# A change to a kernel

A Trainium2 kernel in raw Bass. Each change is traced through the code before it is run; then its result is given, and at the end why.

## The inputs

From the reference program:

~~~python
kernel_name = 'mk_decoder_postln_d1_seqx_r8_d3d1ed'
~~~

The reference program's inputs, by name, type and shape:

~~~text
x: float32 [64, 64, 256]
ctx_2048: float32 [64, 64, 256]
L0_attn_qkv_w: float32 [768, 256]
L0_attn_qkv_b: float32 [768]
L0_attn_out_w: float32 [256, 256]
L0_attn_out_b: float32 [256]
L0_attn_alibi_slopes: float32 [16]
L0_xattn_Wh: float32 [2, 128, 128]
L0_xattn_wg_w: float32 [256, 256]
L0_xattn_wo_w: float32 [256, 256]
L0_xattn_gn_gamma: float32 [256]
L0_xattn_gn_beta: float32 [256]
L0_ffn_gate_w: float32 [64, 256]
L0_ffn_experts_w1: float32 [64, 176, 256]
L0_ffn_experts_w2: float32 [64, 256, 176]
L0_ffn_shared_gate_up: float32 [704, 256]
L0_ffn_shared_down: float32 [256, 352]
~~~

## The kernel

This version passes the check below. Parts that the changes do not touch are left out, as marked.

~~~python
from contextlib import ExitStack
import math
import numpy as np
import concourse.bass as bass
from concourse import mybir
F32 = mybir.dt.float32
BF16 = mybir.dt.bfloat16
I32 = mybir.dt.int32
U32 = mybir.dt.uint32
ACT = mybir.ActivationFunctionType
ALU = mybir.AluOpType
AX = mybir.AxisListType.X
P = 128
B, S, D = 64, 64, 256
T = B * S
NT = T // P
H, HD = 16, 16
VD = HD + 1
RH = 2
E, I, K = 64, 176, 6
IC = I // 2
SH = 2 * I
SC = 3
SE = (0, P, SH - P)
BLOCKS = T * K // P + E
FILL = 4
BW = BLOCKS + 8
WS = 4
ROW = D + 2 * K
NOWHERE = 1 << 20
SPARE = BLOCKS - 1
HUGE = 3e38
CHOSEN = 1 << 16
ORD = NT + 1
ORDER = [8 * m + 2 * g + par for g in range(4) for m in range(2) for par in range(2)]
LN_EPS, GN_EPS = 1e-5, 1e-3
PAGE = ("need", "start", "filled", "beyond", "taken", "base", "place", "moved", "top")
PER_TILE = {"pt_ready": 2, "pt_evac": 2, "w_copied": 4, "h_ready": 2, "page_steps": len(PAGE)}
IM = 128
IR = I - IM
IQ = 64
UW = 2 * (IM + IQ) + 2 * D
QUAD_CREDIT = {"ux_evac": 4, "silu_done": 5, "y_evac": 6}
CREDIT = 6
def decoder_layer(nc, a, out):
    listd = nc.dram_tensor("expert_rows", ((BLOCKS + 1) * P, ROW), F32, kind="Internal").ap()
    yd = nc.dram_tensor("expert_results", (T * K, D), F32, kind="Internal").ap()
    with ExitStack() as ctx:
        def sb(name, shape, dt=F32):
            return ctx.enter_context(nc.sbuf_tensor(name, shape, dt))
        sems = {}
        def sem(name):
            if name not in sems:
                sems[name] = ctx.enter_context(nc.semaphore(name))
            return sems[name]
        def ev(name, t):
            n = PER_TILE.get(name, 1)
            return sem(name), (t + 1 + CREDIT) * n
        def paged(step, t):
            return sem("page_steps"), (t + CREDIT) * len(PAGE) + PAGE.index(step) + 1
        def clipped(name, t):
            return ev(name, min(t, NT - 1) if isinstance(t, int) else t)
        def half(name, t, h):
            return sem(name), (t + CREDIT) * 2 + h + 1
        def credit(eng, *names):
            for name in names:
                eng.sem_inc(sem(name), QUAD_CREDIT.get(name, CREDIT) * PER_TILE.get(name, 1))
        def tiles(eng, lags, ways=2):
            deep = -(-max(l for l, _ in lags) // ways) * ways
            for s in range(deep):
                for l, f in lags:
                    if s - l >= 0:
                        f((s - l) // ways, (s - l) % ways)
            with eng.Fori(0, (NT - deep) // ways) as i:
                for r in range(ways):
                    for l, f in lags:
                        f(i + (deep + r - l) // ways, (r - l) % ways)
            for s in range(NT, NT + deep):
                for l, f in lags:
                    if 0 <= s - l < NT:
                        f((s - l) // ways, (s - l) % ways)
        def expert_of(group, v):
            return (group & (E - 1)) + ((group >> (4 + 2 * v)) & 3) if v else group & (E - 1)
        def quad(name, q):
            return sem(name), q + 1 + QUAD_CREDIT[name]
        def quads(eng, lags, looked_up=(), table=None, per=1, top=1 << 12):
            deep = 4
            looped = eng.value_load(looped_n[0:1, 0:1], min_val=T * K // P // 8 - deep // 2, max_val=BLOCKS // 8 - deep // 2)
            def words_of(q):
                return [eng.value_load(table[0:1, bass.ds(q * per + v, 1)], min_val=0, max_val=top - 1) for v in range(per)]
            def run(k_of, wanted, words=None, then=None):
                for s in range(2):
                    word = words[s] if words else None
                    for n, (l, f) in enumerate(lags):
                        if wanted(s - l):
                            k, u = k_of(s - l), (s - l) % 2
                            if f in looked_up:
                                if word is None:
                                    word = words_of(2 * k + u)
                                f(k, u, *word)
                            else:
                                f(k, u)
                        if n == 0 and then is not None:
                            then(s)
            for g in range(deep // 2):
                run(lambda x: (x + 2 * g) // 2, lambda x: x + 2 * g >= 0)
            if looked_up:
                first_q = deep - max(l for l, f in lags if f in looked_up)
                ahead = []
                for n in range(2 * per):
                    reg = eng.alloc_register()
                    ahead.append(reg)
                    eng.reg_load(reg, table[0:1, first_q * per + n:first_q * per + n + 1])
            with eng.Fori(0, looped) as i:
                if looked_up:
                    words = [[eng.snap(ahead[r * per + v], min_val=0, max_val=top - 1) for v in range(per)] for r in range(2)]
                    def load_ahead(s):
                        for n in range(s * per, (s + 1) * per):
                            eng.reg_load(ahead[n], table[0:1, bass.ds(i * (2 * per) + (first_q + 2) * per + n, 1)])
                    run(lambda x: i + (deep + x) // 2, lambda x: True, words, load_ahead)
                else:
                    run(lambda x: i + (deep + x) // 2, lambda x: True)
            for g in range(deep // 2):
                run(lambda x: looped + (deep + x + 2 * g) // 2, lambda x: x + 2 * g < 0)
        consts = {}
        def const(name, src, shape, dt=F32):
            consts[name] = (sb("c_" + name, shape, dt), src)
            return consts[name][0]
        first_consts = ("ident", "wht", "wqkv", "bqk", "bv", "kpar", "rel", "causal", "slopes", "wout", "bout",
                        "tri_f")
        kc = "(c p) n -> p c n"
        ident = const("ident", a["ident"], [P, P])
        wqkv = const("wqkv", a["wqkv_t"].rearrange(kc, p=P), [P, 2, 3 * D])
        bqk = const("bqk", a["b_qk"], [P, 4])
        bv = const("bv", a["b_v"], [P, 2])
        kpar = const("kpar", a["k_parity"], [P, 2])
        rel = const("rel", a["rel"], [P, S])
        causal = const("causal", a["causal"], [P, S])
        slopes = const("slopes", a["slopes"], [P, H])
        wout = const("wout", a["wout_t"].rearrange(kc, p=P), [P, 2, D])
        bout = const("bout", a["b_out"], [P, D])
        wht = const("wht", a["wh_t"].rearrange("h e d -> e h d"), [P, RH, P])
# ... lines 143 to 150 left out
        tri_f = const("tri_f", a["tri"], [P, P])
# ... lines 152 to 156 left out
        sdn = sb("c_sdn", [P, SC, D])
        tri = sb("tri", [P, P], BF16)
        ones = sb("ones", [P, P], BF16)
        bqs = sb("bqs", [P, 2])
        m2 = sb("m2", [P, RH, P])
# ... lines 162 to 169 left out
        def part(shape):
            n = math.prod(shape)
            flat = arena[:, taken[0]:taken[0] + n]
            taken[0] += n
            names = "abc"[:len(shape)]
            return flat.rearrange(f"p ({' '.join(names)}) -> p {' '.join(names)}", **dict(zip(names[1:], shape[1:])))
# ... lines 176 to 202 left out
        adiag = sb("adiag", [P, RH, S])
# ... lines 204 to 222 left out
        fill, after, offset, need, jump, base, place, current = (
            sb(n, [P, E]) for n in ("fill", "after", "offset", "need", "jump", "base", "place", "current"))
# ... lines 225 to 254 left out
        def carve(count, n):
            i = x_used[0]
            x_used[0] += count * n
            return arena[:, i:i + count * n].rearrange("p (b n) -> p b n", b=count)
# ... lines 259 to 271 left out
        psum = ctx.enter_context(nc.psum_tensor("psum", [P, 8, 512], F32))
        def bank(i, n=2):
            return psum[:, i, 0:n * P].rearrange("p (c n) -> p c n", c=n)
# ... lines 275 to 279 left out
        ps_v, ps_ot = bank(7, 4)[:, 0:2, :], bank(7, 4)[:, 2:4, :]
# ... lines 281 to 294 left out
        def rows(t):
            return bass.ds(t * P, P)
        def slot(buf, t):
            names = "bcd"[:len(buf.shape) - 2]
            spaced = " ".join(names)
            return buf[:, bass.ds(t, 1)].rearrange(f"p a {spaced} -> p (a {names[0]}) {' '.join(names[1:])}")
        def load(eng, dst, src, name):
            eng.dma_start(dst, src).then_inc(sem(name), 16)
        def ld(name, k, u, n=1):
            return sem(f"{name}{u}"), 16 * n * (k + 1)
        def stored(name, k, u):
            return sem(f"{name}{u}"), 16 * (k + 1)
        def prime(eng, *names):
            for name in names:
                n = primed[0]
                primed[0] += 1
                eng.dma_start(junk[0:1, n:n + 1], a["ident"][0:1, n:n + 1]).then_inc(sem(name), 16)
        def two(stage):
            return lambda k, u: stage(2 * k + u // 2, u % 2)
        primed = [0]
        n_first, n_late = 16 * len(first_consts), 16 * (len(consts) - len(first_consts) + 2)
        def settle(eng):
            eng.sem_inc(sem("waits_passed"), 1)
        @block.sync
        def _(sp):
            for name in first_consts:
                sp.dma_start(consts[name][0][:], consts[name][1]).then_inc(sem("first_consts"), 16)
            for t in range(2):
                load(sp, xt[t][:], a["x_t"][:, t * P:(t + 1) * P].rearrange("(c p) n -> p c n", p=P), f"xt_ld{t}")
            prime(sp, "out_st0", "out_st1", "out_st2", "out_st3")
            sp.wait_ge(sem("zeroed"), 5)
            def load_a(k, u):
                t = 2 * k + u
                sp.wait_ge(*ev("xnb_done", t - 2))
                load(sp, xn[u][:], a["x"][rows(2 * k + u), :], f"xn_ld{u}")
            def fill(k, u):
                for i in range(2):
                    sp.dma_start(listd[bass.ds((2 * (2 * k + u) + i) * FILL * P, FILL * P), :]
                                 .rearrange("(h p) n -> p h n", p=P), zeros[:]).then_inc(sem("filled"), 16)
            def load_b(k, u):
                t = 2 * k + u
                sp.wait_ge(*ev("a_added", t - 2))
                load(sp, cbt[u][:], a["ctx_t"][:, bass.ds(t * P, P)].rearrange("(c p) n -> p c n", p=P), f"cbt_ld{u}")
            tiles(sp, [(0, load_a), (0, fill), (6, load_b)])
            def load_c(k, u):
                t = 4 * k + u
                sp.wait_ge(*ev("zw_ready", t - 4))
                load(sp, cn[u][:], a["ctx"][rows(t), :], f"cn_ld{u}")
            tiles(sp, [(0, load_c)], ways=4)
            sp.wait_ge(*ev("zw_ready", NT - 1))
            def load_weights(e, i):
                sp.dma_start(ring[:, i, :], a["w_experts"][bass.ds(e, 1)].rearrange("a p n -> (a p) n"))\
                  .then_inc(sem("w_ld"), 16)
            for i in range(WS):
                if i:
                    sp.wait_ge(sem("w_ld"), 16 * i)
                load_weights(i, i)
            sp.wait_ge(sem("tables"), 1)
            with sp.Fori(1, E // WS) as k:
                for i in range(WS):
                    e = WS * k + i
                    done = sp.value_load(first[0:1, bass.ds(e - WS + 1, 1)], min_val=0, max_val=BLOCKS)
                    sp.wait_ge(sem("w_ld"), 16 * e)
                    settle(sp)
                    sp.wait_ge(sem("w_copied"), done + 4 * CREDIT)
                    settle(sp)
                    load_weights(e, i)
            units = sp.value_load(units_n[0:1, 0:1], min_val=T * K // P // 8, max_val=BLOCKS // 8)
            for u in range(2):
                sp.wait_ge(sem(f"y_out{u}"), units * 64 + 16)
                settle(sp)
            def load_e(k, u):
                t = 4 * k + u
                sp.wait_ge(*ev("ln3_sum", t - 4))
                load(sp, y6[u].rearrange("p k n -> p (k n)"),
                     yd.rearrange("(t k) n -> t (k n)", k=K)[rows(t), :], f"y6_ld{u}")
            tiles(sp, [(0, load_e)], ways=4)
        @block.tensor
        def _(pe):
            credit(pe, "qk_ready", "v_ready", "s_ready", "pt_ready", "o_ready", "ot_ready", "r_ready",
                   "xbt_ready", "mxt_ready", "a_added", "zw_ready", "co_ready", "ct_ready",
                   "cr_ready", "x2t_ready", "lg_ready", "gu_ready", "rank_ready", "sd_ready",
                   "ux_ready", "h_ready", "y_ready")
            pe.wait_ge(sem("first_consts"), n_first)
            for h in range(RH):
                m = pe.matmul(ps_ot[:, h, :], wht[:, h, :], wht[:, h, :], start=True, stop=True)
            m.then_inc(sem("m2_ready"), 1)
            pe.wait_ge(sem("m2_done"), 1)
            def project_v(k, u):
                t = 2 * k + u
                pe.wait_ge(*ld("xt_ld", k, u))
                pe.wait_ge(*ev("v_evac", t - 1))
                pe.wait_ge(*ev("ot_evac", t - 3))
                for b in range(2):
                    for c in range(2):
                        for par in range(2):
                            col = 2 * D + par * P
                            q = pe.matmul(ps_v[par * S:(par + 1) * S, b, :], xt[u][:, c, b * S:(b + 1) * S],
                                          wqkv[:, c, col:col + P], start=c == 0, stop=c == 1)
                q.then_inc(sem("v_ready"), 1)
# ... lines 395 to 404 left out
            def prob_transpose(h):
                def stage(k, u):
                    t = 2 * k + u
                    if h == 0:
                        pe.wait_ge(*ev("exp_done", t))
                    pe.wait_ge(*half("pt_evac", t + h - 1, 1 - h))
                    for g in range(4):
                        g2 = 4 * h + g
                        q = pe.transpose(ps_pt[:, g, :], prob[u][:, 2 * g2:2 * g2 + 2, :]
                                         .rearrange("p a s -> p (a s)"), ident[:])
                    q.then_inc(sem("pt_ready"), 1)
                return stage
# ... lines 417 to 440 left out
            def out_transpose(k, u):
                t = 2 * k + u
                pe.wait_ge(*ev("o_norm", t))
                pe.wait_ge(*clipped("v_evac", t + 2))
                for c in range(2):
                    q = pe.transpose(ps_ot[:, c, :], on[u][:, c * P:(c + 1) * P], ident[:])
                q.then_inc(sem("ot_ready"), 1)
# ... lines 448 to 464 left out
                    q = pe.transpose(ps_bt[:, c, :], xb[u][:, c * P:(c + 1) * P], ident[:])
                q.then_inc(sem("xbt_ready"), 1)
            def b_mix(k, u):
                t = 2 * k + u
                pe.wait_ge(*ev("xbt_evac", t))
                pe.wait_ge(*ev("mxt_evac", t - 1))
                for h in range(RH):
                    q = pe.matmul(ps_bm[:, h, :], m2[:, h, :], slot(xtall, t)[:, h, :], start=True, stop=True)
                q.then_inc(sem("mxt_ready"), 1)
            def b_scores(k, u):
                t = 2 * k + u
                pe.wait_ge(*ev("mxt_evac", t))
                pe.wait_ge(*ld("cbt_ld", k, u))
# ... lines 478 to 486 left out
            pe.wait_ge(*ev("ln1_sum", NT - 1))
            pe.wait_ge(sem("late_consts"), n_late)
            pe.wait_ge(*ev("a_kept", NT - 1))
            for h in range(RH):
# ... lines 491 to 504 left out
            def c_out(k, u):
                t = 2 * k + u
                pe.wait_ge(*ev("z_evac", t))
                pe.wait_ge(*ev("gn_done", t - 1))
                for h in range(RH):
                    q = pe.matmul(ps_co[:, h * P:(h + 1) * P], zt[u][:, h, :], wh[:, h, :], start=True, stop=True)
                q.then_inc(sem("co_ready"), 1)
            def c_transpose(k, u):
                t = 2 * k + u
                pe.wait_ge(*ev("gn_done", t))
                pe.wait_ge(*ev("yt_done", t - 1))
                for c in range(2):
                    q = pe.transpose(ps_ct[:, c, :], ln["gn", u][5][:, c * P:(c + 1) * P], ident[:])
                q.then_inc(sem("ct_ready"), 1)
            def c_project(k, u):
                t = 2 * k + u
                pe.wait_ge(*ev("gt_done", t))
                pe.wait_ge(*ev("xsh_done", t - 4))
                for c in range(2):
                    q = pe.matmul(ps_cr, gt[u][:, c, :], wo[:, c, :], start=c == 0, stop=c == 1)
                q.then_inc(sem("cr_ready"), 1)
# ... lines 526 to 539 left out
            def ranks(k, u):
                t = 2 * k + u
                pe.wait_ge(*ev("mask_done", t))
                for ps, w in ((ps_before, tri), (ps_total, ones)):
                    q = pe.matmul(ps, w[:], chosen[u][:], start=True, stop=True)
                q.then_inc(sem("rank_ready"), 1)
# ... lines 546 to 571 left out
            pe.matmul(ps_start, tri_f[0:E, 0:E], pages_of, start=True, stop=True)
            pe.matmul(ps_cum, pages_of, tri_f[0:E, 0:E + 1], start=True, stop=True).then_inc(sem("cum_ready"), 1)
            pe.wait_ge(sem("own_b_done"), 1)
            pe.matmul(ps_exp, ones_f[0:E, :], before_b, start=True, stop=True)
            pe.matmul(ps_first, starts, own_b, start=True, stop=True).then_inc(sem("first_ready"), 1)
            pe.wait_ge(sem("page_list_done"), 2)
            pe.matmul(ps_page, page_list, own_b, start=True, stop=True).then_inc(sem("page_ready"), 1)
            pe.wait_ge(sem("found_done"), 1)
            pe.matmul(ps_order, ones_f[0:ORD, :], found, start=True, stop=True).then_inc(sem("order_ready"), 1)
            pe.wait_ge(sem("tables"), 1)
            def b_down(k, u):
# ... lines 583 to 617 left out
                        m = pe.transpose(ps_ux[:, v // 2, (2 * (v % 2) + c) * P:(2 * (v % 2) + c + 1) * P],
                                         ur[:, 4 * u + v, c * P:(c + 1) * P], ident[:])
                m.then_inc(sem("ux_ready"), 1)
            quads(pe, [(3, b_down), (2, b_up), (1, b_x_t)])
        @block.scalar
        def _(act):
            act.preload_act_table(ACT.Exp)
            credit(act, "v_evac", "ln1_done", "gn_done", "ln2_done", "ln3_done", "q_evac", "exp_done", "pt_evac", "ot_evac", "xbt_evac", "z_evac", "w_evac", "yt_done",
                   "x2t_evac", "lg_evac", "ntop_done", "wexp_done", "tope_done", "th_done",
                   "silu_done", "y_evac")
            act.wait_ge(sem("first_consts"), n_first)
            act.activation(bqs[:], bqk[:, 0:2], ACT.Copy, scale=float(HD) ** -0.5).then_inc(sem("bqs_done"), 1)
            act.wait_ge(sem("bqs_done"), 1)
            act.wait_ge(sem("vbd_zeroed"), 6)
            act.wait_ge(sem("m2_ready"), 1)
            act.activation(m2[:], ps_ot, ACT.Copy).then_inc(sem("m2_done"), 1)
            def load_late():
                for name, (t_, src) in consts.items():
                    if name not in first_consts:
                        act.dma_start(t_[:], src).then_inc(sem("late_consts"), 16)
                act.dma_start(sdn[:, 0:2, :], a["sdn_t"][0:2 * P, :].rearrange("(c p) n -> p c n", p=P)).then_inc(sem("late_consts"), 16)
                act.wait_ge(sem("zeroed"), 5)
                act.dma_start(sdn[3 * P - SH:, 2, :], a["sdn_t"][2 * P:, :]).then_inc(sem("late_consts"), 16)
            def load_xt(k, u):
                t = 2 * k + u
                if not isinstance(t, int) or t >= 2:
                    act.wait_ge(*ev("qk_ready", t - 2))
                    load(act, xt[u][:], a["x_t"][:, bass.ds(t * P, P)].rearrange("(c p) n -> p c n", p=P), f"xt_ld{u}")
                if isinstance(t, int) and t == 5:
                    load_late()
            def norm_apply(name, t, u, src, dst=None):
                act.wait_ge(*ev(name + "_rstd", t))
                _, _, _, _, rs, y = ln[name, u]
                act.activation(y[:] if dst is None else dst, src, ACT.Identity, bias=shift[name, u][1][:],
                               scale=rs[:]).then_inc(sem(name + "_done"), 1)
            def apply1(k, u):
                act.wait_ge(*ev("xb_kept", 2 * k + u - 2))
                act.wait_ge(*ev("xbt_ready", 2 * k + u - 2))
                norm_apply("ln1", 2 * k + u, u, ln["ln1", u][0][:], xb[u][:])
# ... lines 657 to 663 left out
            def exps(k, u):
                t = 2 * k + u
                act.wait_ge(*ev("centred", t))
                act.activation(prob[u][:], prob[u][:], ACT.Exp).then_inc(sem("exp_done"), 1)
            def pt_evac(h):
                def stage(k, u):
                    t = 2 * k + u
                    if h == 0:
                        act.wait_ge(*ev("o_ready", t - 2))
                    act.wait_ge(*half("pt_ready", t, h))
                    act.activation(pt[u][:, 4 * h:4 * h + 4, :], ps_pt, ACT.Copy).then_inc(sem("pt_evac"), 1)
                return stage
            def v_evac(k, u):
                t = 2 * k + u
                act.wait_ge(*ev("v_ready", t))
                act.wait_ge(*ev("o_ready", t - 2))
                for par in range(2):
                    own = slice(par * S, (par + 1) * S)
                    q = act.activation(vbd[u][own].rearrange("p b (g a d) -> p b g a d", a=2, d=VD)[:, :, :, par, 0:HD],
                                       ps_v[own].rearrange("p b (g d) -> p b g d", d=HD), ACT.Copy)
                q.then_inc(sem("v_evac"), 1)
            def ot_evac(k, u):
                t = 2 * k + u
# ... lines 687 to 691 left out
            def xbt_evac(k, u):
                t = 2 * k + u
                act.wait_ge(*ev("xbt_ready", t))
                act.activation(slot(xtall, t), ps_bt, ACT.Copy).then_inc(sem("xbt_evac"), 1)
            tiles(act, [(2, v_evac), (3, exps), (2, q_evac), (7, xbt_evac), (3, pt_evac(0)), (0, load_xt), (6, apply1),
                        (3, pt_evac(1)), (4, ot_evac)])
            act.wait_ge(sem("late_consts"), n_late)
            def z_evac(k, u):
                t = 2 * k + u
                act.wait_ge(*ev("zw_ready", t))
                act.wait_ge(*ev("co_ready", t - 2))
                act.activation(zt[u][:], ps_z, ACT.Copy).then_inc(sem("z_evac"), 1)
            def w_evac(k, u):
                t = 2 * k + u
                act.wait_ge(*ev("zw_ready", t))
                act.wait_ge(*ev("gt_done", t - 2))
                act.activation(wt[u][:], ps_w, ACT.Relu).then_inc(sem("w_evac"), 1)
            def group_apply(k, u):
                t = 2 * k + u
                act.wait_ge(*ev("ct_ready", t - 2))
                act.wait_ge(*ev("pair_done", t))
                act.activation(ln["gn", u][5][:], ps_co, ACT.Identity, bias=pair_sh[u][:, 0:1],
                               scale=pair_rs[u][:, 0:1]).then_inc(sem("gn_done"), 1)
# ... lines 715 to 731 left out
            def x2t_evac(k, u):
                t = 2 * k + u
                act.wait_ge(*ev("x2t_ready", t))
                act.wait_ge(*ev("gu_ready", t - 2))
                act.activation(x2t[u][:], ps_x2t, ACT.Copy).then_inc(sem("x2t_evac"), 1)
            def lg_evac(k, u):
                t = 2 * k + u
                act.wait_ge(*ev("lg_ready", t))
                act.wait_ge(*ev("rest_done", t - 2))
                act.activation(lg[u][:, 0:E], ps_lg, ACT.Copy).then_inc(sem("lg_evac"), 1)
            def top6_negative(k, u):
                t = 2 * k + u
                act.wait_ge(*ev("top_done", t))
                act.wait_ge(*ev("wexp_done", t - 2))
                act.activation(ntop[u][:], top[u][:, 0:1], ACT.Copy, scale=-1.0).then_inc(sem("ntop_done"), 1)
            def w_exp(k, u):
                t = 2 * k + u
                act.wait_ge(*ev("ntop_done", t))
                act.activation(slot(weights, t), top[u][:, 0:K], ACT.Exp, bias=ntop[u][:],
                               accum_out=wsum[:, bass.ds(t, 1)]).then_inc(sem("wexp_done"), 1)
            def top6_float(k, u):
                t = 4 * k + u
                act.wait_ge(*ev("topi_done", t))
                act.activation(row[u][:, D:D + K], topi[u % 2][:, 0:K], ACT.Copy).then_inc(sem("tope_done"), 1)
            def th_g(k, u):
                t = 2 * k + u
                act.wait_ge(*ev("gu_ready", t))
                act.wait_ge(*ev("sg_done", t - 2))
                act.activation(th[u], ps_g, ACT.Tanh, scale=0.5).then_inc(sem("th_done"), 1)
# ... lines 761 to 775 left out
            def y_evac(k, u):
                act.wait_ge(*ev("y_ready", 2 * k + u))
                act.wait_ge(sem(f"y_out{u}"), 64 * k + 16)
                act.activation(uy[:, 4 * u:4 * u + 2, :], ps_uy[:, 0:2, :], ACT.Copy)
                act.activation(uy[:, 4 * u + 2:4 * u + 4, :], ps_uy[:, 2:4, :], ACT.Copy).then_inc(sem("y_evac"), 1)
# ... lines 781 to 789 left out
            def apply3(k, u):
                act.wait_ge(*stored("out_st", k, u))
                norm_apply("ln3", 4 * k + u, u, ln["ln3", u][0][:])
            def store_e(k, u):
                t = 4 * k + u
                act.wait_ge(*ev("ln3_done", t))
                act.dma_start(out[rows(t), :], ln["ln3", u][5][:]).then_inc(sem(f"out_st{u}"), 16)
# ... lines 797 to 800 left out
        def _(pool):
# ... lines 802 to 805 left out
            for h in range(2):
                pool.dma_start(junk[0:1, 12 + h:13 + h], a["ident"][0:1, h:h + 1]).then_inc(sem(f"y_out{h}"), 16)
            pool.wait_ge(sem("pool_const"), 4)
            credit(pool, "xnb_done", "ln1_rstd", "ln3_rstd", "scattered", "ln1_var", "ln3_var", "ln1_pow", "ln3_pow",
                   "pair_pow", "pair_done")
            pool.wait_ge(sem("first_consts"), n_first)
            def rstd(name, col, ways=2):
                def stage(k, u):
                    t = ways * k + u
                    _, _, mv, ve, rs, _ = ln[name, u]
                    pool.wait_ge(*ev(name + "_mv", t))
                    pool.tensor_tensor(ve[:], mv[:, 1:2], eps[:, col:col + 1], ALU.add).then_inc(sem(name + "_var"), 1)
                    pool.wait_ge(*ev(name + "_var", t))
                    pool.wait_ge(*ev(name + "_done", t - ways))
                    pool.tensor_tensor(rs[:], ve[:], mhalf[:], ALU.pow)
                    nm, sh_ = shift[name, u]
                    pool.tensor_tensor(nm[:], mv[:, 0:1], minus[:], ALU.mult).then_inc(sem(name + "_pow"), 1)
                    pool.wait_ge(*ev(name + "_pow", t))
                    pool.tensor_tensor(sh_[:], nm[:], rs[:], ALU.mult).then_inc(sem(name + "_rstd"), 1)
                return stage
            def add_bias(k, u):
                t = 2 * k + u
                pool.wait_ge(*ld("xn_ld", k, u))
                pool.wait_ge(*ev("ln1_sum", t - 2))
                pool.tensor_tensor(xnb[u][:], xn[u][:], bout[:], ALU.add).then_inc(sem("xnb_done"), 1)
            tiles(pool, [(0, add_bias), (2, rstd("ln1", 0))])
            pool.wait_ge(sem("filled"), 16 * 2 * NT)
            def pair_rstd(t, u):
# ... lines 834 to 840 left out
                pool.wait_ge(*ev("pair_pow", t))
                pool.tensor_tensor(pair_sh[u][:], pair_nm[u][:], pair_rs[u][:], ALU.mult).then_inc(sem("pair_done"), 1)
            def pair(k, u):
                pair_rstd(4 * k + u, u % 2)
# ... lines 845 to 855 left out
            def scatter_end(k, u):
                pool.wait_ge(sem(f"scatter{u}"), 16 * K * (k + 1))
                pool.sem_inc(sem("scattered"), 1)
# ... lines 859 to 871 left out
        def _(dve):
            dve.memset(zeros[:], 0.0).then_inc(sem("zeroed"), 1)
            dve.memset(abd[:], 0.0).then_inc(sem("zeroed"), 1)
            dve.memset(ones[:], 1.0).then_inc(sem("zeroed"), 1)
            for u in range(2):
                dve.memset(vbd[u][:], 0.0).then_inc(sem("vbd_zeroed"), 1)
            dve.wait_ge(sem("vbd_zeroed"), 2)
            for u in range(2):
                for par in range(2):
                    own = vbd[u][par * S:(par + 1) * S].rearrange("p b (g a d) -> p b g a d", a=2, d=VD)
                    dve.memset(own[:, :, :, par, HD:VD], 1.0).then_inc(sem("vbd_zeroed"), 1)
            dve.memset(sdn[0:32, 2, :], 0.0).then_inc(sem("zeroed"), 1)
            credit(dve, "k_evac", "s_read", "max_done", "centred", "rinv_done", "o_norm", "ln1_sum",
                   "ln1_stat", "ln1_mv", "mxt_evac", "gn_stat", "gn_mv", "gt_done",
                   "ln2_sum", "ln2_stat", "ln2_mv", "top_done", "topi_done",
                   "gn_nm", "ln2_nm", "topm_done", "rest_done", "mask_done", "page_steps",
                   "rank_read", "dest_done", "sg_done", "sh_done", "xsh_done", "xb_kept", "a_kept", "ux_evac", "w_copied",
                   "udest_done", "uplace_done", "uplaces_done", "ln3_sum", "ln3_stat", "ln3_mv")
            dve.wait_ge(sem("first_consts"), n_first)
            dve.scalar_tensor_tensor(tri[:], ident[:], float(CHOSEN), tri_f[:], ALU.mult, ALU.add).then_inc(sem("zeroed"), 1)
            for h in range(H):
                q = dve.scalar_tensor_tensor(bias[:, h, :], rel[:], slopes[:, h:h + 1], causal[:], ALU.mult, ALU.add)
            q.then_inc(sem("bias_done"), 1)
            dve.wait_ge(sem("bqs_done"), 1)
            dve.memset(adiag[:], 0.0)
            dve.memset(fill[:], 0.0).then_inc(sem("bias_done"), 1)
            dve.wait_ge(sem("bias_done"), 2)
            dve.wait_ge(sem("zeroed"), 5)
            def norm_stats(name, t, u, src, ways=2):
                norm_sums(name, t, u, src)
                norm_mean(name, t, u, ways)
            def norm_sums(name, t, u, src):
                dve.bn_stats(ln[name, u][1][:], src).then_inc(sem(name + "_stat"), 1)
            def norm_mean(name, t, u, ways=2):
                _, st, mv, _, _, _ = ln[name, u]
                dve.wait_ge(*ev(name + "_stat", t))
                dve.wait_ge(*ev(name + "_done", t - ways))
                settle(dve)
                dve.bn_aggr(mv[:], st[:]).then_inc(sem(name + "_mv"), 1)
            def o_inverse(k, u):
                t = 2 * k + u
                dve.wait_ge(*ev("o_ready", t))
                dve.wait_ge(*ev("o_norm", t - 2))
                dve.reciprocal(rinv[u][:], ps_o.rearrange("p (h d) -> p h d", d=VD)[:, :, HD]).then_inc(sem("rinv_done"), 1)
# ... lines 916 to 932 left out
            def residual1(k, u):
                t = 2 * k + u
                dve.wait_ge(*ev("r_ready", t))
                dve.wait_ge(*ev("xnb_done", t))
                dve.wait_ge(*ev("ln1_done", t - 2))
                dve.tensor_tensor(ln["ln1", u][0][:], ps_r, xnb[u][:], ALU.add).then_inc(sem("ln1_sum"), 1)
            def sums1(k, u):
                t = 2 * k + u
                dve.wait_ge(*ev("ln1_sum", t))
                norm_sums("ln1", t, u, ln["ln1", u][0][:])
            def mean1(k, u):
                norm_mean("ln1", 2 * k + u, u)
# ... lines 945 to 956 left out
            def keep_x1(k, u):
                t = 2 * k + u
                dve.wait_ge(*ev("ln1_done", t))
                dve.tensor_copy(slot(xall, t), xb[u][:]).then_inc(sem("xb_kept"), 1)
            def mxt_evac(k, u):
                t = 2 * k + u
                dve.wait_ge(*ev("mxt_ready", t))
                dve.wait_ge(*ev("a_added", t - 2))
                dve.tensor_copy(mxt[u][:], ps_bm).then_inc(sem("mxt_evac"), 1)
            def keep_a(k, u):
                t = 2 * k + u
                dve.wait_ge(*ev("a_added", t))
                dve.wait_ge(*ev("a_kept", t - 1))
                dve.tensor_tensor(adiag[:], adiag[:], ps_a, ALU.add).then_inc(sem("a_kept"), 1)
            tiles(dve, [(0, k_evac), (7, keep_a), (6, mxt_evac), (0, softmax), (3, residual1), (1, o_inverse), (3, sums1), (1, o_norm),
                        (3, mean1), (5, keep_x1)])
            dve.wait_ge(sem("late_consts"), n_late)
            dve.wait_ge(sem("ad_ready"), 1)
            dve.tensor_tensor(araw[:], ps_ad, decay[:], ALU.mult).then_inc(sem("araw_done"), 1)
            dve.wait_ge(sem("araw_done"), 1)
            dve.tensor_scalar(afloor[:], araw[:], 1.0, None, ALU.max).then_inc(sem("araw_done"), 1)
            dve.wait_ge(sem("araw_done"), 2)
            for b in range(2):
                half_ = slice(b * S, (b + 1) * S)
                dve.scalar_tensor_tensor(abd[half_, :, half_], araw[half_, :, :], -1.0, afloor[half_, :, :],
                                         ALU.mult, ALU.max)\
                   .then_inc(sem("abd_done"), 1)
            dve.memset(ones_f[:], 1.0)
            for u in range(2):
                dve.memset(lg[u][:, E:E + 2], HUGE)
                dve.memset(topm[u][:, K:8], HUGE)
                dve.memset(pair_ve[u][:], 1.0)
                dve.memset(pair_nm[u][:], 0.0)
            dve.memset(pages[1][:], float((E - 1) * P))
            dve.tensor_scalar(current[:], iota_e[:, 0:E], float(P), None, ALU.mult).then_inc(sem("pages_begun"), 1)
            dve.wait_ge(sem("pages_begun"), 1)
            def pair_in(name, col, ahead):
                def stage(k, u):
                    t = 4 * k + u
                    own = (u + ahead) % 2
                    mv = ln[name, u % 2][2]
                    dve.wait_ge(*ev(name + "_mv", t))
                    dve.wait_ge(*ev("pair_done", t + ahead - 2))
                    dve.tensor_scalar(pair_ve[own][:, col:col + 1], mv[:, 1:2], (GN_EPS, LN_EPS)[col], None, ALU.add)
                    dve.tensor_scalar(pair_nm[own][:, col:col + 1], mv[:, 0:1], -1.0, None, ALU.mult)                       .then_inc(sem(name + "_nm"), 1)
                return stage
            def group_sums(k, u):
                t = 2 * k + u
                dve.wait_ge(*ev("co_ready", t))
                norm_sums("gn", t, u, ps_co)
            def group_mean(k, u):
                norm_mean("gn", 2 * k + u, u)
            def gated(k, u):
                t = 2 * k + u
                dve.wait_ge(*ev("yt_done", t))
                dve.wait_ge(*ev("w_evac", t))
                dve.wait_ge(*ev("cr_ready", t - 2))
                dve.tensor_tensor(gt[u][:], yt[u][:], wt[u][:], ALU.mult).then_inc(sem("gt_done"), 1)
            def residual2(k, u):
                t = 2 * k + u
                r = ln["ln2", u][0]
                dve.wait_ge(*ev("cr_ready", t))
                dve.wait_ge(*ev("ln2_done", t - 2))
                dve.tensor_tensor(r[:], ps_cr, slot(xall, t), ALU.add).then_inc(sem("ln2_sum"), 1)
            def sums2(k, u):
                t = 2 * k + u
                dve.wait_ge(*ev("ln2_sum", t))
                norm_sums("ln2", t, u, ln["ln2", u][0][:])
            def mean2(k, u):
                norm_mean("ln2", 2 * k + u, u)
            def top6(k, u):
                t = 2 * k + u
                dve.wait_ge(*ev("lg_evac", t))
                dve.wait_ge(*ev("wexp_done", t - 2))
                settle(dve)
                dve.max(top[u][:], lg[u][:, 0:E]).then_inc(sem("top_done"), 1)
            def top6_only(k, u):
                t = 2 * k + u
                dve.wait_ge(*ev("top_done", t))
                dve.tensor_copy(topm[u][:, 0:K], top[u][:, 0:K]).then_inc(sem("topm_done"), 1)
            def top6_index(k, u):
                t = 2 * k + u
                dve.wait_ge(*ev("top_done", t))
                settle(dve)
                dve.max_index(topi[u][:], top[u][:], lg[u][:, 0:E]).then_inc(sem("topi_done"), 1)
            def top6_out(k, u):
                t = 2 * k + u
                dve.wait_ge(*ev("topm_done", t))
                settle(dve)
                dve.match_replace(rest[u][:], topm[u][:], lg[u][:], -HUGE).then_inc(sem("rest_done"), 1)
            def top6_mask(k, u):
                t = 2 * k + u
                dve.wait_ge(*ev("rest_done", t))
                dve.wait_ge(*ev("rank_ready", t - 2))
                dve.tensor_scalar(chosen[u][:], rest[u][:, 0:E], -HUGE / 2, None, ALU.is_le).then_inc(sem("mask_done"), 1)
            def page_offsets(k, u):
                t = 2 * k + u
                dve.wait_ge(*ev("rank_ready", t))
                dve.wait_ge(*paged("filled", t - 1))
                dve.tensor_tensor(offset[:], ps_before, fill[:], ALU.add)
                dve.tensor_tensor(after[:], ps_total, fill[:], ALU.add).then_inc(sem("rank_read"), 1)
            def page_need(k, u):
                dve.wait_ge(*ev("rank_read", 2 * k + u))
                dve.tensor_scalar(need[:], after[:], float(P), float(P), ALU.is_gt, ALU.mult).then_inc(sem("page_steps"), 1)
            def page_start(k, u):
                t = 2 * k + u
                dve.wait_ge(*paged("need", t))
                dve.tensor_tensor_scan(pages[u][:], ones_f[:], need[:], pages[1 - u][:, E - 1:E], ALU.mult, ALU.add)                   .then_inc(sem("page_steps"), 1)
            def page_filled(k, u):
                dve.tensor_tensor(fill[:], after[:], need[:], ALU.subtract).then_inc(sem("page_steps"), 1)
            def page_beyond(k, u):
                dve.wait_ge(*paged("start", 2 * k + u))
                dve.scalar_tensor_tensor(jump[:], offset[:], float(CHOSEN + P), pages[u][:], ALU.is_ge, ALU.mult)                   .then_inc(sem("page_steps"), 1)
            def page_taken(k, u):
                t = 2 * k + u
                dve.scalar_tensor_tensor(slot(taken_pages, t), after[:], float(P), pages[u][:], ALU.is_gt, ALU.mult)                   .then_inc(sem("page_steps"), 1)
            def page_base(k, u):
                t = 2 * k + u
                dve.wait_ge(*paged("beyond", t))
                dve.scalar_tensor_tensor(base[:], current[:], float(P), jump[:], ALU.add, ALU.max).then_inc(sem("page_steps"), 1)
            def page_place(k, u):
                dve.wait_ge(*paged("base", 2 * k + u))
                dve.tensor_tensor(place[:], offset[:], base[:], ALU.add).then_inc(sem("page_steps"), 1)
            def page_moved(k, u):
                t = 2 * k + u
                dve.wait_ge(*paged("taken", t))
                dve.tensor_tensor(current[:], current[:], slot(taken_pages, t), ALU.max).then_inc(sem("page_steps"), 1)
            def page_top(k, u):
                dve.wait_ge(*paged("place", 2 * k + u))
                settle(dve)
                dve.max(top_place[:], place[:]).then_inc(sem("page_steps"), 1)
            def destinations(k, u):
                t = 4 * k + u
                dve.wait_ge(*paged("top", t))
                dve.wait_ge(*ev("scattered", t - 4))
                dve.tensor_scalar(dest[u][:], top_place[:, 0:K], float(-CHOSEN - P), None, ALU.add).then_inc(sem("dest_done"), 1)
            def shared_gate(k, u):
                t = 2 * k + u
                dve.wait_ge(*ev("th_done", t))
                dve.wait_ge(*ev("sh_done", t - 2))
                dve.scalar_tensor_tensor(sg[u], th[u], 1.0, ps_g, ALU.add, ALU.mult).then_inc(sem("sg_done"), 1)
            def shared_mul(k, u):
                t = 2 * k + u
                dve.wait_ge(*ev("sg_done", t))
                dve.wait_ge(*ev("sd_ready", t - 2))
                dve.scalar_tensor_tensor(sh[u], sg[u], 0.5, ps_u, ALU.mult, ALU.mult).then_inc(sem("sh_done"), 1)
            def add_shared(k, u):
                t = 4 * k + u
                dve.wait_ge(*ev("sd_ready", t))
                dve.wait_ge(*ev("ln2_done", t))
                dve.tensor_tensor(slot(xall, t), ps_sd, row[u][:, 0:D], ALU.add).then_inc(sem("xsh_done"), 1)
# ... lines 1108 to 1115 left out
            def done(q):
                steps[0] += 1
                q.then_inc(sem("tab"), 1)
                dve.wait_ge(sem("tab"), steps[0])
# ... lines 1120 to 1182 left out
            def place_sum(k, u):
                q = 2 * k + u
                dve.wait_ge(*ev("uplace_done", q))
                dve.wait_ge(*ev("udest_done", q - 2))
                dve.tensor_reduce(uplace_s[u][:], uplace[:], AX, ALU.add).then_inc(sem("uplaces_done"), 1)
            def place_int(k, u):
                dve.wait_ge(*ev("uplaces_done", 2 * k + u))
                dve.wait_ge(sem(f"y_out{u}"), 64 * k + 16)
                dve.tensor_scalar(udest[u][:], uplace_s[u][:], float(NOWHERE), None, ALU.add)\
                   .then_inc(sem("udest_done"), 1)
# ... lines 1193 to 1195 left out
                def stage(k, u):
                    t = 4 * k + u
                    r = ln["ln3", u][0]
                    if j == 0:
                        dve.wait_ge(*ld("y6_ld", k, u))
                        dve.wait_ge(*ev("ln3_done", t - 4))
                    else:
                        dve.wait_ge(sem(f"e_chain{u % 2}"), (K - 1) * (2 * k + u // 2) + j)
                    dve.scalar_tensor_tensor(r[:], y6[u][:, j, :], weights[:, bass.ds(t, 1), j:j + 1]
                                             .rearrange("p a k -> p (a k)"), r[:] if j else slot(xall, t),
                                             ALU.mult, ALU.add)\
                       .then_inc(sem(f"e_chain{u % 2}" if j < K - 1 else "ln3_sum"), 1)
                return stage
            def sums3(k, u):
                dve.wait_ge(*ev("ln3_sum", 4 * k + u))
                norm_sums("ln3", 4 * k + u, u, ln["ln3", u][0][:])
            def mean3(k, u):
                norm_mean("ln3", 4 * k + u, u, 4)
            tiles(dve, [(2, sums3), (0, add_slot(0)), (1, add_slot(3)), (2, mean3), (0, add_slot(1)), (1, add_slot(4)),
                        (0, add_slot(2)), (1, add_slot(5))], ways=4)
def _shape_constants():
# ... lines 1217 to 1223 left out
    dec_t = np.tile(dec.transpose(2, 0, 1), (2, 1, 1))
# ... lines 1225 to 1238 left out
def kernel(x, ctx_2048, L0_attn_qkv_w, L0_attn_qkv_b, L0_attn_out_w, L0_attn_out_b, L0_attn_alibi_slopes,
# ... lines 1240 to 1275 left out
    aps = {n: nc.dram_tensor("in_" + n, v.shape, F32, kind="ExternalInput").ap() for n, v in arrays.items()}
    out = nc.dram_tensor("out_rows", (T, D), F32, kind="ExternalOutput").ap()
# ... lines 1278 to 1281 left out
~~~

## The check

Each version is built for the chip and then run in the instruction-level simulator with its race detector on. The run must end, and the outputs must be finite and agree with the reference within bounds. A version can fail by a data race, a semaphore race, a deadlock, NaN or inf, wrong values, a read of memory that it has not written, or a refusal by the build. The simulator fills memory that was never written with NaN and refuses most reads of bytes that still belong to an earlier tile.

## Change 1, to the kernel above

~~~diff
--- before.py
+++ after.py
@@ -126,8 +126,8 @@
         def const(name, src, shape, dt=F32):
             consts[name] = (sb("c_" + name, shape, dt), src)
             return consts[name][0]
-        first_consts = ("ident", "wht", "wqkv", "bqk", "bv", "kpar", "rel", "causal", "slopes", "wout", "bout",
-                        "tri_f")
+        qkv_consts, bias_consts = ("wqkv", "bqk", "kpar"), ("rel", "slopes", "causal")
+        first_consts = ("ident", "wout", "bout", "bv", "wht", "tri_f")
         kc = "(c p) n -> p c n"
         ident = const("ident", a["ident"], [P, P])
         wqkv = const("wqkv", a["wqkv_t"].rearrange(kc, p=P), [P, 2, 3 * D])
@@ -312,17 +312,23 @@
         def two(stage):
             return lambda k, u: stage(2 * k + u // 2, u % 2)
         primed = [0]
-        n_first, n_late = 16 * len(first_consts), 16 * (len(consts) - len(first_consts) + 2)
+        late_consts = [(t_[:], src) for name, (t_, src) in consts.items()
+                       if name not in qkv_consts + bias_consts + first_consts]
+        late_consts += [(sdn[:, 0:2, :], a["sdn_t"][0:2 * P, :].rearrange("(c p) n -> p c n", p=P)),
+                        (sdn[3 * P - SH:, 2, :], a["sdn_t"][2 * P:, :])]
+        n_qkv, n_bias, n_first, n_late = (16 * len(x) for x in (qkv_consts, bias_consts, first_consts, late_consts))
+        def load_consts(eng, name, wanted):
+            for c in wanted:
+                eng.dma_start(consts[c][0][:], consts[c][1]).then_inc(sem(name), 16)
         def settle(eng):
             eng.sem_inc(sem("waits_passed"), 1)
         @block.sync
         def _(sp):
-            for name in first_consts:
-                sp.dma_start(consts[name][0][:], consts[name][1]).then_inc(sem("first_consts"), 16)
+            load_consts(sp, "qkv_consts", qkv_consts[0:1])
             for t in range(2):
                 load(sp, xt[t][:], a["x_t"][:, t * P:(t + 1) * P].rearrange("(c p) n -> p c n", p=P), f"xt_ld{t}")
-            prime(sp, "out_st0", "out_st1", "out_st2", "out_st3")
-            sp.wait_ge(sem("zeroed"), 5)
+            load_consts(sp, "first_consts", first_consts)
+            sp.wait_ge(sem("zeroed"), 4)
             def load_a(k, u):
                 t = 2 * k + u
                 sp.wait_ge(*ev("xnb_done", t - 2))
@@ -331,6 +337,9 @@
                 for i in range(2):
                     sp.dma_start(listd[bass.ds((2 * (2 * k + u) + i) * FILL * P, FILL * P), :]
                                  .rearrange("(h p) n -> p h n", p=P), zeros[:]).then_inc(sem("filled"), 16)
+                if isinstance(k, int) and 2 <= 2 * k + u < 6:
+                    for dst, src in late_consts[2 * k + u - 2::4]:
+                        sp.dma_start(dst, src).then_inc(sem("late_consts"), 16)
             def load_b(k, u):
                 t = 2 * k + u
                 sp.wait_ge(*ev("a_added", t - 2))
@@ -341,6 +350,7 @@
                 sp.wait_ge(*ev("zw_ready", t - 4))
                 load(sp, cn[u][:], a["ctx"][rows(t), :], f"cn_ld{u}")
             tiles(sp, [(0, load_c)], ways=4)
+            prime(sp, "out_st0", "out_st1", "out_st2", "out_st3")
             sp.wait_ge(*ev("zw_ready", NT - 1))
             def load_weights(e, i):
                 sp.dma_start(ring[:, i, :], a["w_experts"][bass.ds(e, 1)].rearrange("a p n -> (a p) n"))\
@@ -375,16 +385,17 @@
                    "xbt_ready", "mxt_ready", "a_added", "zw_ready", "co_ready", "ct_ready",
                    "cr_ready", "x2t_ready", "lg_ready", "gu_ready", "rank_ready", "sd_ready",
                    "ux_ready", "h_ready", "y_ready")
-            pe.wait_ge(sem("first_consts"), n_first)
-            for h in range(RH):
-                m = pe.matmul(ps_ot[:, h, :], wht[:, h, :], wht[:, h, :], start=True, stop=True)
-            m.then_inc(sem("m2_ready"), 1)
-            pe.wait_ge(sem("m2_done"), 1)
+            pe.wait_ge(sem("qkv_consts"), n_qkv)
             def project_v(k, u):
                 t = 2 * k + u
                 pe.wait_ge(*ld("xt_ld", k, u))
                 pe.wait_ge(*ev("v_evac", t - 1))
                 pe.wait_ge(*ev("ot_evac", t - 3))
+                if isinstance(t, int) and t == 1:
+                    pe.wait_ge(sem("first_consts"), n_first)
+                    for h in range(RH):
+                        m = pe.matmul(ps_ot[:, h, :], wht[:, h, :], wht[:, h, :], start=True, stop=True)
+                    m.then_inc(sem("m2_ready"), 1)
                 for b in range(2):
                     for c in range(2):
                         for par in range(2):
@@ -468,6 +479,8 @@
                 t = 2 * k + u
                 pe.wait_ge(*ev("xbt_evac", t))
                 pe.wait_ge(*ev("mxt_evac", t - 1))
+                if isinstance(t, int) and t == 0:
+                    pe.wait_ge(sem("m2_done"), 1)
                 for h in range(RH):
                     q = pe.matmul(ps_bm[:, h, :], m2[:, h, :], slot(xtall, t)[:, h, :], start=True, stop=True)
                 q.then_inc(sem("mxt_ready"), 1)
@@ -621,30 +634,21 @@
             quads(pe, [(3, b_down), (2, b_up), (1, b_x_t)])
         @block.scalar
         def _(act):
+            load_consts(act, "qkv_consts", qkv_consts[1:])
+            load_consts(act, "bias_consts", bias_consts)
             act.preload_act_table(ACT.Exp)
             credit(act, "v_evac", "ln1_done", "gn_done", "ln2_done", "ln3_done", "q_evac", "exp_done", "pt_evac", "ot_evac", "xbt_evac", "z_evac", "w_evac", "yt_done",
                    "x2t_evac", "lg_evac", "ntop_done", "wexp_done", "tope_done", "th_done",
                    "silu_done", "y_evac")
-            act.wait_ge(sem("first_consts"), n_first)
+            act.wait_ge(sem("qkv_consts"), n_qkv)
             act.activation(bqs[:], bqk[:, 0:2], ACT.Copy, scale=float(HD) ** -0.5).then_inc(sem("bqs_done"), 1)
             act.wait_ge(sem("bqs_done"), 1)
             act.wait_ge(sem("vbd_zeroed"), 6)
-            act.wait_ge(sem("m2_ready"), 1)
-            act.activation(m2[:], ps_ot, ACT.Copy).then_inc(sem("m2_done"), 1)
-            def load_late():
-                for name, (t_, src) in consts.items():
-                    if name not in first_consts:
-                        act.dma_start(t_[:], src).then_inc(sem("late_consts"), 16)
-                act.dma_start(sdn[:, 0:2, :], a["sdn_t"][0:2 * P, :].rearrange("(c p) n -> p c n", p=P)).then_inc(sem("late_consts"), 16)
-                act.wait_ge(sem("zeroed"), 5)
-                act.dma_start(sdn[3 * P - SH:, 2, :], a["sdn_t"][2 * P:, :]).then_inc(sem("late_consts"), 16)
             def load_xt(k, u):
                 t = 2 * k + u
                 if not isinstance(t, int) or t >= 2:
                     act.wait_ge(*ev("qk_ready", t - 2))
                     load(act, xt[u][:], a["x_t"][:, bass.ds(t * P, P)].rearrange("(c p) n -> p c n", p=P), f"xt_ld{u}")
-                if isinstance(t, int) and t == 5:
-                    load_late()
             def norm_apply(name, t, u, src, dst=None):
                 act.wait_ge(*ev(name + "_rstd", t))
                 _, _, _, _, rs, y = ln[name, u]
@@ -677,6 +681,10 @@
                 t = 2 * k + u
                 act.wait_ge(*ev("v_ready", t))
                 act.wait_ge(*ev("o_ready", t - 2))
+                if isinstance(t, int) and t == 1:
+                    act.wait_ge(sem("first_consts"), n_first)
+                    act.wait_ge(sem("m2_ready"), 1)
+                    act.activation(m2[:], ps_ot, ACT.Copy).then_inc(sem("m2_done"), 1)
                 for par in range(2):
                     own = slice(par * S, (par + 1) * S)
                     q = act.activation(vbd[u][own].rearrange("p b (g a d) -> p b g a d", a=2, d=VD)[:, :, :, par, 0:HD],
@@ -887,16 +895,13 @@
                    "gn_nm", "ln2_nm", "topm_done", "rest_done", "mask_done", "page_steps",
                    "rank_read", "dest_done", "sg_done", "sh_done", "xsh_done", "xb_kept", "a_kept", "ux_evac", "w_copied",
                    "udest_done", "uplace_done", "uplaces_done", "ln3_sum", "ln3_stat", "ln3_mv")
-            dve.wait_ge(sem("first_consts"), n_first)
-            dve.scalar_tensor_tensor(tri[:], ident[:], float(CHOSEN), tri_f[:], ALU.mult, ALU.add).then_inc(sem("zeroed"), 1)
+            dve.wait_ge(sem("bias_consts"), n_bias)
             for h in range(H):
                 q = dve.scalar_tensor_tensor(bias[:, h, :], rel[:], slopes[:, h:h + 1], causal[:], ALU.mult, ALU.add)
             q.then_inc(sem("bias_done"), 1)
-            dve.wait_ge(sem("bqs_done"), 1)
-            dve.memset(adiag[:], 0.0)
-            dve.memset(fill[:], 0.0).then_inc(sem("bias_done"), 1)
-            dve.wait_ge(sem("bias_done"), 2)
-            dve.wait_ge(sem("zeroed"), 5)
+            dve.wait_ge(sem("qkv_consts"), n_qkv)
+            dve.wait_ge(sem("bias_done"), 1)
+            dve.wait_ge(sem("zeroed"), 4)
             def norm_stats(name, t, u, src, ways=2):
                 norm_sums(name, t, u, src)
                 norm_mean(name, t, u, ways)
@@ -967,6 +972,9 @@
                 t = 2 * k + u
                 dve.wait_ge(*ev("a_added", t))
                 dve.wait_ge(*ev("a_kept", t - 1))
+                if isinstance(t, int) and t == 0:
+                    dve.memset(adiag[:], 0.0).then_inc(sem("bias_done"), 1)
+                    dve.wait_ge(sem("bias_done"), 2)
                 dve.tensor_tensor(adiag[:], adiag[:], ps_a, ALU.add).then_inc(sem("a_kept"), 1)
             tiles(dve, [(0, k_evac), (7, keep_a), (6, mxt_evac), (0, softmax), (3, residual1), (1, o_inverse), (3, sums1), (1, o_norm),
                         (3, mean1), (5, keep_x1)])
@@ -981,6 +989,9 @@
                 dve.scalar_tensor_tensor(abd[half_, :, half_], araw[half_, :, :], -1.0, afloor[half_, :, :],
                                          ALU.mult, ALU.max)\
                    .then_inc(sem("abd_done"), 1)
+            dve.wait_ge(sem("first_consts"), n_first)
+            dve.scalar_tensor_tensor(tri[:], ident[:], float(CHOSEN), tri_f[:], ALU.mult, ALU.add).then_inc(sem("zeroed"), 1)
+            dve.memset(fill[:], 0.0)
             dve.memset(ones_f[:], 1.0)
             for u in range(2):
                 dve.memset(lg[u][:, E:E + 2], HUGE)
@@ -990,6 +1001,7 @@
             dve.memset(pages[1][:], float((E - 1) * P))
             dve.tensor_scalar(current[:], iota_e[:, 0:E], float(P), None, ALU.mult).then_inc(sem("pages_begun"), 1)
             dve.wait_ge(sem("pages_begun"), 1)
+            dve.wait_ge(sem("zeroed"), 5)
             def pair_in(name, col, ahead):
                 def stage(k, u):
                     t = 4 * k + u
~~~

### Trace

1. Hunks in order, facts only.
 - `first_consts` is split: `qkv_consts` (wqkv, bqk, kpar), `bias_consts` (rel, slopes, causal), `first_consts` (ident, wout, bout, bv, wht, tri_f).
 - `late_consts` becomes a list of pairs with two sdn pieces; the counts `n_qkv`, `n_bias`, `n_first`, `n_late` are recomputed; `load_consts` is added.
 - sync: wqkv, two xt tiles, then first_consts; the `zeroed` wait goes from 5 to 4; the late loads move into `fill`; the `out_st` priming moves after `load_c`.
 - tensor: the start waits for `qkv_consts`; the m2 matmuls (ps_ot, bank 7) move into `project_v` at t=1; the `m2_done` wait moves to `b_mix` at t=0.
 - scalar: loads bqk, kpar and the bias consts; `load_late` is dropped; the m2 copy moves into `v_evac` at t=1.
 - vector: waits for bias and qkv consts; drops the `bqs_done` wait; the adiag memset moves into `keep_a`; tri and the fill memset move after abd.

2. Counts. `qkv_consts` gets 16 from sync (`qkv_consts[0:1]`) and 32 from scalar (`[1:]`), 48 in all, and every waiter uses 48. `bias_consts` gets 48 and vector waits for 48. `first_consts` gets 6×16 = 96. All are full totals, so partial DMA completions cannot meet a wait; the Trainium skill's DMA page says only the full count means that the data has landed. Together the three tuples hold the 12 old names, none lost.

3. Do all late loads get issued? `fill` has lag 0, and sync's largest lag is 6, so deep = 6 and the prologue runs s = 0..5 with Python integers. The test `2 <= 2 * k + u < 6` holds at s = 2, 3, 4, 5, giving slices `[0::4]` to `[3::4]`, which cover the list exactly once. In the Fori, k is not an int; in the epilogue `fill` has s ≥ NT and is not called. The sum equals `n_late`. `consts` is already complete there, since the old `n_late` used `len(consts)` at the same line.

4. Is sdn safe? Vector clears `sdn[0:32, 2, :]` and the DMA writes from 3·128−352 = 32 upward, so the partitions are disjoint. The old scalar wait on `zeroed` ≥ 5 also passed the memset on to whoever waits on `late_consts`. Sync now waits on `zeroed` ≥ 4 before any late load. The first four increments are zeros, abd, ones and the sdn memset, all issued by vector before tri. The chain is kept.

5. Is `zeroed` ever short? Sync waits for 4 and needs only memsets that vector issues before any wait on constants. Vector waits for 4, then for 5 after tri. Nothing printed waits for 5 earlier, and the tri wait on `first_consts` depends on sync DMAs issued before sync's first wait. No cycle here.

6. Bank 7: `ps_v` takes columns 0..255 and `ps_ot` 256..511. Do the moved matmuls disturb values, since start=True clears bits over the bank and quadrants? In `project_v(1)` the waits come first: `v_evac(0)` means that the ps_v of tile 0 has been read. The m2 matmuls then run, followed by the tile 1 v matmuls, whose c=0 has start=True and c=1 accumulates. No open group is interrupted; the clear touches bits, not data, as the Trainium skill's PSUM page says, so m2 data survives the v matmuls.

7. Does scalar read bank 7 while tensor writes it? `v_evac(1)` waits on `v_ready(1)`, attached to the last v matmul, then on `first_consts`, then on `m2_ready`, and only then copies `ps_ot`. The next writer is `project_v(2)`, which waits on `v_evac(1)`, incremented by scalar after the m2 copy in its FIFO. `out_transpose(0)` waits on `v_evac(2)`. So both the conflict and an overwrite of m2's source are closed.

8. Does t=1 occur as an int in all these places? `v_evac` has lag 2 and scalar's deep is 8, so t=1 is step 3 in the prologue. In `project_v` it is an early prologue trip too. `keep_a` has lag 7 with deep 8, so t=0 falls at s=7, still an int. The lag of `b_mix` is in left-out lines; trip t=0 is an int in any prologue, since s−l = 0 is reached for l < deep, and for l = deep (an even lag) r=0 of the Fori would be symbolic. That needs `b_mix` to carry an even lag equal to tensor's deep; vector takes `mxt_evac` at lag 6 and `keep_a` at 7, whose `a_added` comes from a stage after `b_mix` on tensor, so the later stages naturally carry the larger lag. Not settled by a printed line, but slim.

9. Does tensor use ident before its `first_consts` wait? `prob_transpose(0)` waits on `exp_done(0)`. Scalar's step 3 lists `(2, v_evac)` before `(3, exps)`, so `exps(0)` follows `v_evac(1)`, which needs `v_ready(1)` from `project_v(1)`. Had the transpose preceded `project_v(1)` on tensor, the old kernel would already have hung. So the wait at t=1 comes first. wout comes later through `ot_evac`, and wht sits behind the same wait. bv is [P, 2], which fits the transposed evacuation `ot_evac(0)` at scalar step 4, after the `first_consts` wait at step 3; its use lies in left-out lines. bout is used by pool, which still waits on `n_first`.

10. m2 reader: `b_mix(0)` waits on `m2_done`, set at step 3 of scalar, while xbt_evac(0) is at step 7. Scalar's `v_evac(1)` needs only tensor's tile 1 and sync DMAs, so no deadlock.

11. The dropped starting waits. Tensor formerly inherited `vbd_zeroed` through `m2_done`; scalar still waits for `vbd_zeroed` 6 before its tiles, so any v_evac increment past the credit carries it to attend's input. bqs is written and waited for by scalar. Vector dropped `bqs_done`; the visible need is bqk and kpar, covered by `n_qkv`. k_evac is left out.

12. adiag: memset, increment `bias_done` to 2, wait for 2, then add. The bias steps gave 1. Nothing printed reads adiag before `a_kept`. fill: inside the vector function the name is the SBUF tensor, since sync's `def fill` is local. Its memset precedes the `pages_begun` increment and wait, and the first read is `page_offsets`, later. tri is waited for through `zeroed` ≥ 5, and `ranks` reaches it through `mask_done` from vector.

13. Priming of `out_st`: `apply3` waits for 16·(k+1), and scalar's stores add later. Sync issues the primes after `load_c`, which needs only tensor's zw stage. `apply3` belongs to the last phase, so the wait is met.

14. Weighing. Every moved wait keeps its consumer ordered. The riskiest new access is scalar's late read of `ps_ot` in bank 7, closed by the `v_ready(1)` and `m2_ready` waits and by `pe.wait_ge(*ev("v_evac", t - 1))` in `project_v(2)`. The remaining doubt is the unseen lags and evacuations. The forecast is a pass.

Verdict before the run: it passes the check (chance of passing: 85 in 100).

### Result

The version passed the check. It also gave the right result on a Trainium2 chip.

## Why change 1 passed

A near version deadlocked:

~~~text
DeadlockException: Deadlock detected!
simulate(): machine quiescent with 5 timeline(s) still parked — deadlock:
  The program has branches, so an instruction said to be still to come may never run.
  Core 0: PE is stuck at I-1592 (EventSemaphore, just before kernel.py:504): late_consts (Sem109) is 176 and must be >= 240. Everything found on this core that adds to it has run; SP I-96 (DMACopy, kernel.py:342) is the last in program order.
  Core 0: ACT is stuck at I-2890 (EventSemaphore, just before kernel.py:711): late_consts (Sem109) is 176 and must be >= 240. Everything found on this core that adds to it has run; SP I-96 (DMACopy, kernel.py:342) is the last in program order.
[cut]
~~~

From that version to this one:

~~~diff
--- before.py
+++ after.py
@@ -338,6 +338,6 @@
                     sp.dma_start(listd[bass.ds((2 * (2 * k + u) + i) * FILL * P, FILL * P), :]
                                  .rearrange("(h p) n -> p h n", p=P), zeros[:]).then_inc(sem("filled"), 16)
-                if isinstance(k, int) and 2 <= 2 * k + u < 8:
-                    for dst, src in late_consts[2 * k + u - 2::6]:
+                if isinstance(k, int) and 2 <= 2 * k + u < 6:
+                    for dst, src in late_consts[2 * k + u - 2::4]:
                         sp.dma_start(dst, src).then_inc(sem("late_consts"), 16)
             def load_b(k, u):
~~~

The late loads moved from scalar's `load_late` into `fill` on sync, and `n_late` still demands every one. The riskiest point is whether each piece is issued: for `fill`, whose lag is 0, a Python-integer trip exists only in the prologue of `tiles`.

With `[(0, load_a), (0, fill), (6, load_b)]`, deep is 6, so `fill` has integer trips 0 to 5. In the `Fori`, `isinstance(k, int)` is false, and in the epilogue `fill` is not called because its lag is 0.

The test `2 <= 2 * k + u < 6` uses trips 2, 3, 4 and 5, and the four slices `[2 * k + u - 2::4]` cover the list once. The full count, 240, is 15 DMAs of 16.

The near version used `< 8` and `::6`. Trips 6 and 7 never occur as integers, so slices 4 and 5 were never issued: indices 4, 10, 5 and 11. The remaining 11 DMAs give 176, exactly the message's "is 176 and must be >= 240". PE and ACT then wait for ever.

The deciding rule comes from the code (`tiles` and the `isinstance` guard) and the message confirms it. The chip also gave the right result for this version; no chip run of the near version is shown.

The trace in hindsight. Step 3 decided it: deep 6, integer trips 2 to 5, four slices covering the list, and no call in the epilogue. The near version's 176 against 240 confirms that reading. Step 8 left the lag of `b_mix` open, with the guess that later stages carry larger lags; its early prologue trip for `project_v` rests on the same left-out tensor stage list. Steps 9 and 11 also leaned on the unprinted `ot_evac` and `k_evac`. The pass settles these doubts for the simulator, and the chip result agrees, without showing the lags themselves. Step 14 named bank 7 as the riskiest access; its closing waits hold, but the point that broke nearby was step 3's.

To carry over. When one-time loads are spread over the trips of a software-pipelined loop behind an integer-index test, list the trips that are really unrolled and check that the slices issued on them add up to the count that the consumers wait for.
